# Residual pass of the later FFN weight pieces moved from GpSimd to the Vector engine and interleaved with the prologue chunks

A Trainium2 kernel in raw Bass, reviewed for correctness before it was run.

## The reference

~~~python
import numpy as np
import jax
import jax.numpy as jnp
def _softmax(x, axis=-1):
    return jax.nn.softmax(x, axis=axis)
def _gelu(x):
    return jax.nn.gelu(x, approximate=True)
def _silu(x):
    return jax.nn.silu(x)
def _sigmoid(x):
    return jax.nn.sigmoid(x)
def _layernorm(x, axis=-1, eps=1e-05):
    m = jnp.mean(x, axis=axis, keepdims=True)
    v = jnp.var(x, axis=axis, keepdims=True)
    return (x - m) / jnp.sqrt(v + eps)
def _scatter_add(tgt, idx, src, axis=0):
    return tgt.at[idx].add(src)
def _segment_sum(src, seg, n):
    return jax.ops.segment_sum(src, seg, n)
kernel_name = 'mk_gnn_ffn_d1_gnn_r8_b80fad'
def setup_inputs(seed: int=0):
    np.random.seed(seed)
    _w = jnp.asarray
    def _rec_inputs():
        import jax
        import jax.numpy as jnp
        _gk = jax.random.key(seed)
        x = -0.0003713 + 1 * jax.random.normal(jax.random.fold_in(_gk, 1), (6250, 256), jnp.float32)
        src = jax.random.randint(jax.random.fold_in(_gk, 2), (100000,), 0, 6250, jnp.int32)
        dst = jnp.minimum((6250 * jax.random.uniform(jax.random.fold_in(_gk, 3), (100000,)) ** 2.0).astype(jnp.int32), 49999)
        _o = jnp.argsort(dst, stable=True)
        src = src[_o]
        dst = dst[_o]
        return (x, src, dst)
    x, src, dst = _rec_inputs()
    def _L0_gnn_setup():
        import jax, jax.numpy as jnp
        import numpy as np
        N_NODES = 6250
        N_EDGES = 200000
        IN_FEATS = 256
        HIDDEN = 512
        OUT_FEATS = 256
        EPS = 0.0
        key = jax.random.key(seed)
        ks = jax.random.split(key, 6)
        x = jax.random.normal(ks[0], (N_NODES, IN_FEATS), dtype=jnp.float32)
        edge_row = jax.random.randint(ks[1], (N_EDGES,), 0, N_NODES, dtype=jnp.int32)
        edge_col = jax.random.randint(ks[2], (N_EDGES,), 0, N_NODES, dtype=jnp.int32)
        W1 = jax.random.uniform(ks[3], (IN_FEATS, HIDDEN), dtype=jnp.float32, minval=-1.0 / np.sqrt(IN_FEATS), maxval=1.0 / np.sqrt(IN_FEATS))
        b1 = jnp.zeros((HIDDEN,), dtype=jnp.float32)
        W2 = jax.random.uniform(ks[4], (HIDDEN, OUT_FEATS), dtype=jnp.float32, minval=-1.0 / np.sqrt(HIDDEN), maxval=1.0 / np.sqrt(HIDDEN))
        b2 = jnp.zeros((OUT_FEATS,), dtype=jnp.float32)
        return {'x': x, 'edge_row': edge_row, 'edge_col': edge_col, 'W1': W1, 'b1': b1, 'W2': W2, 'b2': b2}
    _L0_gnn_all = _L0_gnn_setup()
    _L0_gnn_in = {k: v for k, v in _L0_gnn_all.items() if k in ('W1', 'b1', 'W2', 'b2')}
    del _L0_gnn_all
    def _L0_ffn_setup():
        import jax, jax.numpy as jnp
        import numpy as np
        BN_EPS = 0.001
        def _bn(h, g, b, m, v):
            return g * (h - m) * jax.lax.rsqrt(v + BN_EPS) + b
        key = jax.random.key(seed)
        ks = jax.random.split(key, 8)
        B, F, Df = (256, 64, 256)
        E, H, D = (8, 256, 256)
        s1 = 1.0 / np.sqrt(Df)
        s2 = 1.0 / np.sqrt(H)
        return {'x': jax.random.normal(ks[0], (B, F, Df), jnp.float32), 'Wr': jax.random.normal(ks[1], (Df, E), jnp.float32) * s1, 'br': jnp.zeros((E,), jnp.float32), 'W1': jax.random.normal(ks[2], (E, Df, H), jnp.float32) * s1, 'b1': jnp.zeros((E, H), jnp.float32), 'g1': jnp.ones((E, H), jnp.float32), 'be1': jnp.zeros((E, H), jnp.float32), 'm1': jnp.zeros((E, H), jnp.float32), 'v1': jnp.ones((E, H), jnp.float32), 'W2': jax.random.normal(ks[3], (E, H, H), jnp.float32) * s2, 'b2': jnp.zeros((E, H), jnp.float32), 'g2': jnp.ones((E, H), jnp.float32), 'be2': jnp.zeros((E, H), jnp.float32), 'm2': jnp.zeros((E, H), jnp.float32), 'v2': jnp.ones((E, H), jnp.float32), 'Wo': jax.random.normal(ks[4], (E, H, D), jnp.float32) * s2, 'bo': jnp.zeros((E, D), jnp.float32)}
    _L0_ffn_all = _L0_ffn_setup()
    _L0_ffn_in = {k: v for k, v in _L0_ffn_all.items() if k in ('Wr', 'br', 'W1', 'b1', 'g1', 'be1', 'm1', 'v1', 'W2', 'b2', 'g2', 'be2', 'm2', 'v2', 'Wo', 'bo')}
    del _L0_ffn_all
    return {'x': x, 'src': src, 'dst': dst, 'L0_gnn_W1': _L0_gnn_in['W1'], 'L0_gnn_b1': _L0_gnn_in['b1'], 'L0_gnn_W2': _L0_gnn_in['W2'], 'L0_gnn_b2': _L0_gnn_in['b2'], 'L0_ffn_Wr': _L0_ffn_in['Wr'], 'L0_ffn_br': _L0_ffn_in['br'], 'L0_ffn_W1': _L0_ffn_in['W1'], 'L0_ffn_b1': _L0_ffn_in['b1'], 'L0_ffn_g1': _L0_ffn_in['g1'], 'L0_ffn_be1': _L0_ffn_in['be1'], 'L0_ffn_m1': _L0_ffn_in['m1'], 'L0_ffn_v1': _L0_ffn_in['v1'], 'L0_ffn_W2': _L0_ffn_in['W2'], 'L0_ffn_b2': _L0_ffn_in['b2'], 'L0_ffn_g2': _L0_ffn_in['g2'], 'L0_ffn_be2': _L0_ffn_in['be2'], 'L0_ffn_m2': _L0_ffn_in['m2'], 'L0_ffn_v2': _L0_ffn_in['v2'], 'L0_ffn_Wo': _L0_ffn_in['Wo'], 'L0_ffn_bo': _L0_ffn_in['bo']}
def reference(x, src, dst, L0_gnn_W1, L0_gnn_b1, L0_gnn_W2, L0_gnn_b2, L0_ffn_Wr, L0_ffn_br, L0_ffn_W1, L0_ffn_b1, L0_ffn_g1, L0_ffn_be1, L0_ffn_m1, L0_ffn_v1, L0_ffn_W2, L0_ffn_b2, L0_ffn_g2, L0_ffn_be2, L0_ffn_m2, L0_ffn_v2, L0_ffn_Wo, L0_ffn_bo):
    import jax
    import jax.numpy as jnp
    def _L0_gnn_ref(x, edge_row, edge_col, W1, b1, W2, b2):
        import jax, jax.numpy as jnp
        import numpy as np
        N_NODES = 6250
        N_EDGES = 200000
        IN_FEATS = 256
        HIDDEN = 512
        OUT_FEATS = 256
        EPS = 0.0
        agg = jax.ops.segment_sum(x[edge_col], edge_row, num_segments=N_NODES)
        h = agg + (1.0 + EPS) * x
        h = h @ W1 + b1
        out = h @ W2 + b2
        return out
    def _L0_ffn_ref(x, Wr, br, W1, b1, g1, be1, m1, v1, W2, b2, g2, be2, m2, v2, Wo, bo):
        import jax, jax.numpy as jnp
        import numpy as np
        BN_EPS = 0.001
        def _bn(h, g, b, m, v):
            return g * (h - m) * jax.lax.rsqrt(v + BN_EPS) + b
        feat = jnp.mean(x, axis=0)
        w = jax.nn.softmax(feat @ Wr + br, axis=-1)
        h = jnp.einsum('bfd,edh->bfeh', x, W1) + b1
        h = jax.nn.relu(_bn(h, g1, be1, m1, v1))
        h = jnp.einsum('bfeh,ehk->bfek', h, W2) + b2
        h = jax.nn.relu(_bn(h, g2, be2, m2, v2))
        y = jnp.einsum('bfeh,ehd->bfed', h, Wo) + bo
        return jnp.einsum('bfed,fe->bfd', y, w)
    x = x + _L0_gnn_ref(_layernorm(x, axis=-1), src, dst, L0_gnn_W1, L0_gnn_b1, L0_gnn_W2, L0_gnn_b2)
    x = x + _L0_ffn_ref(_layernorm(x, axis=-1)[None], L0_ffn_Wr, L0_ffn_br, L0_ffn_W1, L0_ffn_b1, L0_ffn_g1, L0_ffn_be1, L0_ffn_m1, L0_ffn_v1, L0_ffn_W2, L0_ffn_b2, L0_ffn_g2, L0_ffn_be2, L0_ffn_m2, L0_ffn_v2, L0_ffn_Wo, L0_ffn_bo)[0]
    return x
_drawn_inputs = setup_inputs
def setup_inputs(seed=0):
    import zlib
    import numpy as np
    out = dict(_drawn_inputs(seed))
    spreads = {'L0_gnn_b1': (0.0, 0.1),
     'L0_gnn_b2': (0.0, 0.1),
     'L0_ffn_br': (0.0, 0.398),
     'L0_ffn_b1': (0.0, 0.536),
     'L0_ffn_g1': (1.0, 0.2),
     'L0_ffn_be1': (0.0, 0.544),
     'L0_ffn_m1': (0.0, 0.526),
     'L0_ffn_v1': (1.0, 0.6),
     'L0_ffn_b2': (0.0, 0.381),
     'L0_ffn_g2': (1.0, 0.2),
     'L0_ffn_be2': (0.0, 0.4),
     'L0_ffn_m2': (0.0, 0.391),
     'L0_ffn_v2': (1.0, 0.6),
     'L0_ffn_bo': (0.0, 0.284)}
    factors = {}
    for name, (base, spread) in spreads.items():
        noise = np.random.default_rng([zlib.crc32(name.encode()), seed]).standard_normal(out[name].shape)
        drawn = base * np.exp(spread * noise) if base else spread * noise
        out[name] = jnp.asarray(drawn.astype(out[name].dtype))
    for name, factor in factors.items():
        out[name] = (out[name] * factor).astype(out[name].dtype)
    return out
~~~

## The kernel before

This version passed the check below.

Parts that the change does not touch are left out, as marked.

~~~python
from contextlib import ExitStack
import concourse.bass as bass
from concourse import mybir
F32 = mybir.dt.float32
F16 = mybir.dt.float16
I32 = mybir.dt.int32
ALU = mybir.AluOpType
ACT = mybir.ActivationFunctionType
AX = mybir.AxisListType
ENG = mybir.EngineType
P = 128
N = 6250
D = 256
KD = D // P
HID = 512
KH = HID // P
E_EDGES = 100000
EX = 8
BINS = -(-N // P)
LAST = N - (BINS - 1) * P
NPAD = BINS * P
EP, EF = 125, 800
SW = 1024
NBLK = SW // P
TILES = -(-E_EDGES // P)
BOUND = TILES + BINS - 1
GT = 4
GROUPS = BINS // GT
EPC = 9
PRO = 12
CHUNKS = PRO + EX * (GROUPS - 2) + 2
NENT = EPC * CHUNKS
HE = NENT // 2
NEED = -(-GT * BOUND // BINS)
RW = 12
assert BINS == GROUPS * GT + 1 and NENT >= BOUND and CHUNKS % 2 == 0 and 2 * HE == NENT
assert all(EPC * min(PRO + EX * g + 4, CHUNKS) >= min(NEED * (g + 2), BOUND) for g in range(GROUPS))
assert EPC * (PRO - 3) >= NEED
SLOTS = 2 * EPC
TK_SLOT = (SLOTS * D - NENT) // D
RE = (NENT - SLOTS) // 2
BITS = 13
MASK = (1 << BITS) - 1
KEYBASE = 0x20000000
PADKEY = KEYBASE | (MASK << BITS) | MASK
EPS_LN = 1e-5
EPS_BN = 1e-3
WS = 64.0
BN_NAMES = ["b1", "g1", "be1", "m1", "v1", "b2", "g2", "be2", "m2", "v2"]
def build(nc, x, src, dst, gW1, gb1, gW2, gb2, Wr, br, bn, W1, W2, Wo, bo, out):
    xn_dram = nc.dram_tensor("xn_hilo", (NPAD, 2 * D), F16, kind="Internal").ap()
    xb_dram = nc.dram_tensor("x_plus_bias", (NPAD, D), F32, kind="Internal").ap()
    with ExitStack() as ctx:
        def sb(name, shape, dt):
            return ctx.enter_context(nc.sbuf_tensor(name, shape, dt))
        def ps(name, shape, dt=F32):
            return ctx.enter_context(nc.psum_tensor(name, shape, dt))
        def sem(name):
            return ctx.enter_context(nc.semaphore(name))
# ... lines 60 to 134 left out
        b1c = sb("b1c", [P, KH], F32)
        wst = h2[:].rearrange("p q a k n -> p (q a k n)").bitcast(F32).rearrange(
            "p (s k n) -> p s k n", s=4, k=KD)
        nst = onehot[:].rearrange("p a e n -> p (a e n)")[:, 0:4 * 2 * D].rearrange("p (s d) -> p s d", s=4)
# ... lines 139 to 162 left out
        PA = ps("PA", [P, 2, 512])
        PB = ps("PB", [P, 2, 512])
        PT = ps("PT", [P, 2, 512])
        PN = ps("PN", [P, 2, D])
        PL = ps("PL", [P, 2, D])
        s = {n: sem(n) for n in (
            "edges_in", "x_in", "gnnw_in", "small_in", "consts", "keys", "sorted_step", "turned", "diag",
            "srcf_ready", "counted", "x_summed", "nmean_ready", "x_squared", "var_ready", "xsd_ready", "xrs_ready",
            "xnm_ready", "xb_ready", "xn_ready", "xnhi_ready", "xnlo_ready", "xst_stored", "nst_stored0", "nst_stored1",
            "nst_stored2", "nst_stored3", "xst_stored1", "whi_ready", "wlo_ready",
            "prep_pe", "prep_dve", "prep_act", "firsts", "first_ready", "prep_own", "bn_sqrt", "sched_dve", "sched_pe", "b12_ready",
            "oh_ready", "select", "own", "nmr_ready", "max_ready", "bo_split", "ent_done", "acc_done",
# ... lines 175 to 182 left out
        def GB_ENT(g):
            return min(NEED * (g + 1), NENT) if isinstance(g, int) else g * NEED + NEED
        def thirds(g, e, half=1):
            if isinstance(g, int) and g == GROUPS and e >= 0:
                return 2 * EX * GROUPS + e + 1
            return g * (2 * EX) + (2 * e + half + 1)
        turn_at = []
        block = ctx.enter_context(nc.Block())
        NW = 3 * EX + 1
        def piece(n):
            if n == 3 * EX:
                return Wr.rearrange("(k p) e -> p k e", p=P), EX, wrs[:, :, 0, :], wrs[:, :, 1, :]
# ... lines 195 to 198 left out
        def _(sp):
# ... lines 200 to 213 left out
            sp.dma_start(b2r[:], gb2.rearrange("(a n) -> a n", a=1)).then_inc(s["small_in"], 16)
            with nc.allow_non_contiguous_dma(reason="512 biases, once"):
                sp.dma_start(b1c[:], gb1.rearrange("(c p) -> p c", p=P)).then_inc(s["small_in"], 16)
            def load_weights(pieces):
                for n in pieces:
                    w, width, _, _ = piece(n)
                    if n >= 4:
                        sp.wait_ge(s["whi_ready"], n - 3)
                        sp.wait_ge(s["wlo_ready"], n - 3)
                    sp.dma_start(wst[:, n % 4, :, 0:width], w).then_inc(wst_in[n % 4], 16)
            load_weights(range(W_FIRST + 4))
            for t in range(BINS + LN_LAG):
                if t < BINS:
# ... lines 227 to 229 left out
                if t >= LN_LAG:
# ... lines 231 to 233 left out
                    sp.dma_start(xn_dram[u * P:(u + 1) * P, :], nst[:, u % 4, :]).then_inc(s[f"nst_stored{u % 4}"], 16)
            load_weights(range(W_FIRST + 4, NW))
            sp.wait_ge(s["xst_stored"], 16 * 25)
            sp.wait_ge(s["xst_stored1"], 16 * 24)
# ... lines 238 to 257 left out
            store(1, GT, 1)
            with sp.Fori(1, GROUPS // 2 - 1) as q:
                sp.wait_ge(s["out1"], q * (16 * GT))
                load_x(2 * q + 1, GT, 1)
# ... lines 262 to 264 left out
                store(2 * q + 1, GT, 1)
            sp.wait_ge(s["out1"], 16 * GT * (GROUPS // 2 - 1))
            load_x(GROUPS - 1, GT, 1)
            store(GROUPS - 2, GT, 0)
            sp.wait_ge(s["out0"], 16 * GT * (GROUPS // 2))
            load_x(GROUPS, 1, 0)
            store(GROUPS - 1, GT, 1)
            store(GROUPS, 1, 0)
            sp.wait_ge(s["out0"], 16 * (GT * (GROUPS // 2) + 1))
            sp.wait_ge(s["out1"], 16 * GT * (GROUPS // 2))
        @block.gpsimd
        def _(pool):
            c = [0]
            def step(ins):
                c[0] += 1
                ins.then_inc(s["consts"], 1)
            pool.memset(acc[:, BINS - 1, :], 0.0).then_inc(s["mem0"], 1)
            step(pool.memset(ident[:], 0.0))
            step(pool.iota(pidx[:], pattern=[[0, 1]], base=0, channel_multiplier=1))
            step(pool.iota(iri[:], pattern=[[1, P]], base=0, channel_multiplier=0))
            step(pool.iota(pcoli[:], pattern=[[1, NBLK]], base=0, channel_multiplier=NBLK))
            step(pool.memset(ones[:], 1.0))
            step(pool.memset(epsln[:], EPS_LN))
            step(pool.memset(epsbn[:], EPS_BN))
            step(pool.memset(cnt[:], 0.0))
            step(pool.iota(cbi, pattern=[[P, BINS + 1]], base=0, channel_multiplier=0))
            step(pool.iota(iotk.bitcast(I32), pattern=[[1, NENT]], base=0, channel_multiplier=0))
            pool.wait_ge(s["consts"], 10)
            step(pool.affine_select(out=ident[:], in_=ident[:], compare_op=ALU.not_equal, fill=1.0, base=0,
                                    pattern=[[-1, P]], channel_multiplier=1))
            step(pool.tensor_copy(iota_row[:], iri[:]))
            step(pool.tensor_copy(pcol[:], pcoli[:]))
            step(pool.tensor_copy(bcol[:], pidx[:]))
            step(pool.tensor_copy(tk, iotk.bitcast(I32)))
            step(pool.tensor_copy(cbf, cbi))
            pool.wait_ge(s["consts"], 16)
            step(pool.tensor_copy(iotk, tk))
            step(pool.tensor_scalar(cntb[:], cbf, -1.0, 0.5, ALU.mult, ALU.add))
            split = [0]
            def bias(ins):
                split[0] += 1
                ins.then_inc(s["bo_split"], 1)
                pool.wait_ge(s["bo_split"], split[0])
            high, low = nst[0:3 * EX, 2, 0:D], xst[0:3 * EX, 0, :]
            pool.wait_ge(s["small_in"], 16 * 16)
            bias(pool.tensor_scalar(lowrow[:, 1:2], bcol[0:3 * EX, :], 2 * EX - 0.5, None, ALU.is_gt))
            bias(pool.tensor_scalar(lowrow[:, 0:1], lowrow[:, 1:2], -1.0, 1.0, ALU.mult, ALU.add))
            bias(pool.tensor_copy(high, bosb[:]))
            bias(pool.tensor_tensor(low, bosb[:], high, ALU.subtract))
            bias(pool.tensor_scalar(low, low, lowrow[:, 1:2], None, ALU.mult))
            bias(pool.tensor_scalar(bosb[:], high, lowrow[:, 0:1], None, ALU.mult))
            bias(pool.tensor_tensor(bo3[:], bosb[:], low, ALU.add))
            pool.wait_ge(s["x_summed"], BINS)
            pool.tensor_scalar(nmean[:], sums[:], -1.0 / D, None, ALU.mult).then_inc(s["nmean_ready"], 1)
            def weights_low(pieces):
                for n in pieces:
                    _, width, hi, lo = piece(n)
                    pool.wait_ge(s["whi_ready"], n + 1)
                    pool.tensor_tensor(lo, wst[:, n % 4, :, 0:width], hi, ALU.subtract).then_inc(s["wlo_ready"], 1)
            weights_low(range(W_FIRST))
            pool.wait_ge(s["b12_ready"], 1)
            for t in range(BINS + LN_LAG):
                if t < BINS:
                    if t >= 2:
                        pool.wait_ge(s["xst_stored" if t % 2 == 0 else "xst_stored1"], 16 * (t // 2))
                    pool.tensor_tensor(xst[:, t % 2, :], acc[:, t, :], b12[:], ALU.add).then_inc(s["xb_ready"], 1)
                if t == LN_LAG - 1:
                    pool.wait_ge(s["xrs_ready"], 1)
                    pool.wait_ge(s["nmean_ready"], 1)
                    pool.tensor_tensor(xnm[:], nmean[:], xrs[:], ALU.mult).then_inc(s["xnm_ready"], 1)
                if t >= LN_LAG:
                    u = t - LN_LAG
                    pool.wait_ge(s["xnhi_ready"], u + 1)
                    pool.tensor_tensor(nst[:, u % 4, D:2 * D], acc[:, u, :], nst[:, u % 4, 0:D],
                                       ALU.subtract).then_inc(s["xnlo_ready"], 1)
            weights_low(range(W_FIRST, NW))
            for i in range(4):
                pool.wait_ge(s[f"nst_stored{i}"], 16 * ((BINS - 1 - i) // 4 + 1))
            pool.wait_ge(s["first_ready"], 1)
            for k in range(NENT):
                c, m = divmod(k, EPC)
                if k == TK_SLOT or k == SLOTS:
                    pool.wait_ge(s["ord_ready"], 1)
                if k >= SLOTS:
                    pool.wait_ge(s["ent_done"], k - SLOTS + 1)
                pool.indirect_dma_start(gbuf[:, k % SLOTS, :], None, xn_dram,
                                        bass.IndirectOffsetOnAxis(dsti[:, k:k + 1], 0)).then_inc(gat[k % SLOTS], 16)
        @block.scalar
        def _(act):
            act.wait_ge(s["srcf_ready"], 1)
            act.wait_ge(s["consts"], 18)
            for b in range(BINS + 1):
                if b:
                    act.wait_ge(s["counted"], b)
                nc.scalar.activation(junk[0:EP, :], srcf[0:EP, :], ACT.Sign, bias=cntb[0:EP, b:b + 1],
                                     accum_out=cnt[0:EP, b:b + 1]).then_inc(s["counted"], 1)
            act.wait_ge(s["small_in"], 16 * 16)
            for l in range(2):
                nc.scalar.activation(prw[:, l, 0, :], prm[:, 5 * l + 4, :], ACT.Sqrt,
                                     bias=epsbn[0:2 * EX, :]).then_inc(s["bn_sqrt"], 1)
            act.wait_ge(s["x_in"], 16 * 5)
            jk = junk[:, 0:D]
            for t in range(BINS):
                if t:
                    act.wait_ge(s["x_summed"], t)
                else:
                    act.wait_ge(s["counted"], BINS + 1)
                nc.scalar.activation(jk, acc[:, t, :], ACT.Copy, accum_out=sums[:, t:t + 1]).then_inc(s["x_summed"], 1)
            def weights_high(pieces):
                for n in pieces:
                    _, width, hi, _ = piece(n)
                    act.wait_ge(wst_in[n % 4], 16 * (n // 4 + 1))
                    part = wst[:, n % 4, :, 0:width]
                    nc.scalar.activation(hi, part, ACT.Copy, scale=WS)
                    nc.scalar.activation(part, part, ACT.Copy, scale=WS).then_inc(s["whi_ready"], 1)
            weights_high(range(W_FIRST))
            def prep(ins):
                ins.then_inc(s["prep_act"], 1)
            for c in range(KH):
                prep(nc.scalar.activation(b1b[:, c, :], ones[:], ACT.Copy, scale=b1c[:, c:c + 1]))
            act.wait_ge(s["prep_pe"], 1)
            prep(nc.scalar.activation(w1T.rearrange("p c n -> p (c n)"), PT[:].rearrange("p a n -> p (a n)"), ACT.Copy))
            act.wait_ge(s["prep_pe"], 2)
            prep(nc.scalar.activation(W12[:], PN[:], ACT.Copy))
            prep(nc.scalar.activation(brb[:], PL[:, 1, 0:EX], ACT.Copy))
            nc.scalar.activation(b12[:], PL[:, 0, :], ACT.Copy).then_inc(s["b12_ready"], 1)
            act.wait_ge(s["prep_pe"], 3)
            for l in range(2):
                prep(nc.scalar.activation(bns[:, l, :], PT[:, 0, 32 * l:32 * l + 16], ACT.Copy))
                prep(nc.scalar.activation(bnt[:, l, :], PT[:, 0, 32 * l + 16:32 * l + 32], ACT.Copy))
            act.wait_ge(s["nmean_ready"], 1)
            for t in range(BINS):
                if t:
                    act.wait_ge(s["x_squared"], t)
                else:
                    act.wait_ge(s["x_summed"], BINS)
                nc.scalar.activation(jk, acc[:, t, :], ACT.Square, bias=nmean[:, t:t + 1],
                                     accum_out=sqs[:, t:t + 1]).then_inc(s["x_squared"], 1)
            act.wait_ge(s["x_squared"], BINS)
            nc.scalar.activation(xsd[:], sqs[:], ACT.Sqrt, bias=epsln[:], scale=1.0 / D).then_inc(s["xsd_ready"], 1)
            act.wait_ge(s["xnm_ready"], 1)
            for t in range(BINS):
                act.wait_ge(s["xb_ready"], t + 1)
                nc.scalar.activation(acc[:, t, :], acc[:, t, :], ACT.Identity, bias=xnm[:, t:t + 1],
                                     scale=xrs[:, t:t + 1]).then_inc(s["xn_ready"], 1)
                if t >= 4:
                    act.wait_ge(s[f"nst_stored{t % 4}"], 16 * (t // 4))
                act.wait_ge(s["xn_ready"], t + 1)
                nc.scalar.activation(nst[:, t % 4, 0:D], acc[:, t, :], ACT.Copy).then_inc(s["xnhi_ready"], 1)
            weights_high(range(W_FIRST, NW))
            def rows(g, T):
                act.wait_ge(s["acc_done"], GB_ENT(g))
# ... lines 417 to 477 left out
            act.wait_ge(s["xnlo_ready"], BINS)
            act.wait_ge(s["wlo_ready"], NW)
            rows(0, GT)
            rows_T(0, GT)
# ... lines 482 to 508 left out
            group(0, GT, 0, GT)
            with act.Fori(0, (GROUPS - 4) // 2) as q:
                group(2 * q + 1, GT, 1, GT)
                group(2 * q + 2, GT, 0, GT)
# ... lines 513 to 517 left out
        def _(dve):
            V = nc.vector
# ... lines 520 to 533 left out
            def batch_norm():
# ... lines 535 to 542 left out
                for l in range(2):
                    b_, g_, be_, m_ = [prm[:, 5 * l + i, :] for i in range(4)]
                    own(V.tensor_tensor(prw[:, l, 1, :], prw[:, l, 1, :], g_, ALU.mult), False)
                    own(V.tensor_tensor(prw[:, l, 0, :], b_, m_, ALU.subtract), l == 1)
                own(V.tensor_scalar(prw[:, :, 2, :], prw[:, :, 1, :], 1.0 / WS, None, ALU.mult), False)
                own(V.tensor_tensor(prw[:, :, 3, :], prw[:, :, 0, :], prw[:, :, 1, :], ALU.mult))
# ... lines 549 to 552 left out
            def compare(a_lo, a_hi, o_lo, o_hi):
# ... lines 554 to 556 left out
                dve.wait_ge(s["sorted_step"], cnt_[0])
            def halves(src_, dst_, width, m, mirror):
                a = src_[:, 0:width].rearrange("p (b m) -> p b m", m=m)
                o = dst_[:, 0:width].rearrange("p (b m) -> p b m", m=m)
                h = m // 2
                if mirror:
# ... lines 563 to 569 left out
            def schedule():
# ... lines 571 to 584 left out
                st(V.memset(sm[:, 4:5], 1.0))
                st(V.tensor_tensor(sm[:, 3:4], sm[:, 2:3], sm[:, 1:2], ALU.subtract))
                st(V.scalar_tensor_tensor(out=sm[:, 5:6], in0=sm[:, 3:4], scalar=64.0, in1=bcol[0:BINS, :],
                                          op0=ALU.mult, op1=ALU.add))
                st(V.tensor_scalar(mb[:], ones[0:BINS, 0:BINS], sm[:, 5:6], None, ALU.mult))
                assert nS[0] == SCHED_B
                yield
                dve.wait_ge(s["sched_pe"], 2)
# ... lines 593 to 596 left out
                st(V.tensor_tensor(sm[:, 8:9], sm[:, 6:7], sm[:, 3:4], ALU.add), False)
                st(V.tensor_tensor(sm[:, 9:10], sm[:, 1:2], sm[:, 6:7], ALU.subtract), False)
                st(V.tensor_scalar(Rm[:], iota_row[0:BINS, 0:BINS], sm[:, 7:8], None, ALU.is_equal), False)
                st(V.tensor_scalar(bbc[:], ones[0:BINS, :], bcol[0:BINS, :], None, ALU.mult))
                st(V.tensor_scalar(dbc[:], ones[0:BINS, :], sm[:, 9:10], None, ALU.mult), False)
                st(V.tensor_scalar(Mm[0:BINS, :], iotk[0:BINS, :], sm[:, 6:7], None, ALU.is_ge))
                st(V.scalar_tensor_tensor(out=Mm[0:BINS, :], in0=iotk[0:BINS, :], scalar=sm[:, 8:9],
                                          in1=Mm[0:BINS, :], op0=ALU.is_lt, op1=ALU.mult))
                assert nS[0] == SCHED_M
                yield
                dve.wait_ge(s["sched_pe"], 4)
# ... lines 608 to 612 left out
                st(V.tensor_scalar(bofs[0:1, :, 0:EPC], bk[0:1, :].rearrange("p (c m) -> p c m", m=EPC), float(D),
                                   None, ALU.mult))
                assert nS[0] == SCHED_T
                yield
                dve.wait_ge(s["sched_pe"], 5)
# ... lines 618 to 650 left out
            for level in range(1, 11):
                m = 1 << level
                width = -(-EF // m) * m
                if level == 6:
                    partition_signs()
# ... lines 656 to 661 left out
                while d >= 2:
                    if level == 10 and d == 2:
                        last_step(keyf[cur[0]], keyf[1 - cur[0]], 2)
                    else:
                        halves(keyf[cur[0]], keyf[1 - cur[0]], width, d, d == m)
                    cur[0] = 1 - cur[0]
                    d //= 2
            pieces = schedule()
            for j in range(1, 8):
                for hf in range(2):
# ... lines 672 to 693 left out
                if j in (5, 7):
                    next(pieces)
                o = keyf[1 - cur[0]]
                dve.wait_ge(s["turned"], 4 * (j - 1) + 3)
# ... lines 698 to 711 left out
                if 4 <= j < 7:
                    next(pieces)
            turn_at.append(cnt_[0])
            assert cur[0] == SORTED_IN
            def onehots(c2, par, pair):
                m0, m1 = PAIRS[pair][0], PAIRS[pair][-1] + 1
# ... lines 718 to 788 left out
            def linear_add(g, T, par):
# ... lines 790 to 792 left out
                for i in range(T):
                    own(V.tensor_tensor(xt[:, par, i, :], xt[:, par, i, :], PT[:, i // 2, (i % 2) * D:(i % 2) * D + D],
                                        ALU.add), i == T - 1)
            def statistics(g, T, par, half):
                for i in range(*{0: (0, T // 2), 1: (T // 2, 3 * T // 4), 2: (3 * T // 4, T)}[half]):
                    own(V.bn_stats(stat[:, i, :], xt[:, par, i, :]), i == T - 1)
                if half < 2:
                    return
                own(V.memset(idle[:, 0:1], 0.0), False)
                for i in range(T):
                    ins = V.bn_aggr(mv[:, i, :], stat[:, i, :])
                    if i == T - 1:
                        ins.then_inc(s["var_ready"], 1)
            def shift(g, T):
                dve.wait_ge(s["sd_ready"], g + 1)
                own(V.reciprocal(rstd[:, 0:T], sd[:, 0:T]))
                V.scalar_tensor_tensor(out=nmr[:, 0:T], in0=mv[:, 0:T, 0], scalar=-1.0, in1=rstd[:, 0:T],
                                       op0=ALU.mult, op1=ALU.mult).then_inc(s["nmr_ready"], 1)
            def y_low(g, T, par, k):
                w = T * P
                dve.wait_ge(s["yhi_ready"], g * KD + k + 1)
                V.tensor_tensor(yT[:, par, 1, k, 0:w], PT[:, k, 0:w], yT[:, par, 0, k, 0:w],
                                ALU.subtract).then_inc(s["ylo_ready"], 1)
            def maxima(g, T):
                dve.wait_ge(s["lg_done"], g + 1)
                for i in range(T):
                    own(V.scalar_tensor_tensor(out=lg[:, i, :], in0=PT[:, 0, i * EX:(i + 1) * EX], scalar=1.0 / WS,
                                               in1=brb[:], op0=ALU.mult, op1=ALU.add), i == T - 1)
                own(V.tensor_reduce(mx[:, 0:T], lg[:, 0:T, :], AX.X, ALU.max))
                V.tensor_scalar(nmx[:, 0:T], mx[:, 0:T], -1.0, None, ALU.mult).then_inc(s["max_ready"], 1)
            def router(g, T, par):
                count[0] = g * OWN + ((OWN if T == GT else OWN_LAST) - (T + 3))
                dve.wait_ge(s["ex_ready"], g * GT + T)
                own(V.reciprocal(er[:, 0:T], es[:, 0:T]))
                for i in range(T):
                    own(V.tensor_scalar(wn[:, i, :], ew[:, i, :], er[:, i:i + 1], None, ALU.mult), i == T - 1)
            def router_parts(g, T, par):
                if not first_group(g):
                    dve.wait_ge(s["wT_done"], g)
                own(V.tensor_copy(wh[:, 0:T, :], wn[:, 0:T, :]), False)
                own(V.tensor_scalar(w64[:, par, 0:T, :], wn[:, 0:T, :], 1.0 / WS, None, ALU.mult))
                V.tensor_tensor(w3[:, 0:T, EX:2 * EX], wn[:, 0:T, :], wh[:, 0:T, :], ALU.subtract).then_inc(s["w_ready"], 1)
                for i in (0, 2):
                    V.tensor_copy(w3[:, 0:T, i * EX:(i + 1) * EX], wh[:, 0:T, :]).then_inc(s["w_ready"], 1)
            def biases(g, T, par, half):
                dve.wait_ge(s["bo_done"], g + 1)
                dve.wait_ge(s["y3_added"], thirds(g, 0, half))
                for i in range(2 * half, min(2 * half + 2, T)):
                    ins = V.tensor_tensor(xt[:, par, i, :], xt[:, par, i, :],
                                          PT[:, half, (i % 2) * D:(i % 2) * D + D], ALU.add)
                ins.then_inc(s["bo_added"], 1)
            half_of = [None]
            def lo1(g, e, T, h):
                w = T * P
                dve.wait_ge(s["z1_ready"], g * 2 * EX + 2 * e + h + 1)
                V.tensor_tensor(h1[:, e % 2, 1, h, 0:w], zz[:, 0, h, 0:w], h1[:, e % 2, 0, h, 0:w],
                                ALU.subtract).then_inc(s["lo1_ready"], 1)
            def lo2(g, e, T, h):
                w = T * P
                dve.wait_ge(s["z2_ready"], g * 2 * EX + 2 * e + h + 1)
                V.tensor_tensor(h2[:, e % 2, 1, h, 0:w], zz[:, 1, h, 0:w], h2[:, e % 2, 0, h, 0:w],
                                ALU.subtract).then_inc(s["lo2_ready"], 1)
            def weigh(g, e, T, par, half):
                if T < GT and half:
                    return
                dve.wait_ge(s["l3_done"], thirds(g, e, half))
                if e == 1:
                    dve.wait_ge(s["bo_added"], g * 2 + (half + 1))
                if e == 0:
                    dve.wait_ge(s["own"], (g + 1) * OWN - (OWN - OWN_LAST if T < GT else 0))
                else:
                    dve.wait_ge(s["y3_added"], thirds(g, e - 1, half))
                for i in range(2 * half, min(2 * half + 2, T)):
                    ins = V.scalar_tensor_tensor(out=xt[:, par, i, :], in0=PL[:, i % 2, :], scalar=w64[:, par, i, e:e + 1],
                                                 in1=xt[:, par, i, :], op0=ALU.mult, op1=ALU.add)
                ins.then_inc(s["y3_added"], 1)
            def chunk(c2, par, between=None):
                load_bins(c2, par)
                for pair in range(len(PAIRS)):
                    add_pair(c2, par, pair, True, 2)
                    if between and pair in between:
                        between[pair]()
            chunk(0, 0)
            other_rows()
            chunk(0, 1)
            with dve.Fori(1, PRO // 2 - 2) as c2:
                chunk(c2, 0)
                chunk(c2, 1)
            C2 = PRO // 2 - 2
            chunk(C2, 0)
            chunk(C2, 1, {3: lambda: linear_add(0, GT, 0), 4: lambda: [statistics(0, GT, 0, h) for h in range(3)]})
            chunk(C2 + 1, 0, {0: lambda: shift(0, GT), 3: lambda: y_low(0, GT, 0, 0),
                                  4: lambda: y_low(0, GT, 0, 1)})
            chunk(C2 + 1, 1, {1: lambda: maxima(0, GT)})
            for h in range(2):
                lo1(0, 0, GT, h)
            def group(g, T, par, after, chunks, prev):
                for e in range(EX):
                    c2, cp = PRO // 2 + g * (EX // 2) + e // 2, e % 2
                    has = e < chunks
                    n_g, n_e, n_T = (g, e + 1, T) if e + 1 < EX else (g + 1, 0, after)
                    l_g, l_e, l_T, l_par = (g, e - 1, T, par) if e else (g - 1, EX - 1, prev, 1 - par)
                    nxt = has and (e + 1 < chunks or chunks == EX)
                    if has:
                        load_bins(c2, cp)
                        add_pair(c2, cp, 0, nxt)
                    if n_T:
                        lo1(n_g, n_e, n_T, 0)
                    if after and e == 5:
                        statistics(g + 1, after, 1 - par, 1)
                    if has:
                        add_pair(c2, cp, 1, nxt)
                    if n_T:
                        lo1(n_g, n_e, n_T, 1)
                    if e == 2:
                        biases(g, T, par, 0)
                    if after and e == 5:
                        statistics(g + 1, after, 1 - par, 2)
                    if after and e == 6:
                        y_low(g + 1, after, 1 - par, 0)
                    if after and e == 7:
                        maxima(g + 1, after)
                    if l_T:
                        weigh(l_g, l_e, l_T, l_par, 0)
                    if has:
                        add_pair(c2, cp, 2, nxt)
                    lo2(g, e, T, 0)
                    if e == 2 and T == GT:
                        biases(g, T, par, 1)
                    if after and e == 5:
                        shift(g + 1, after)
                    if after and e == 6:
                        y_low(g + 1, after, 1 - par, 1)
                    if after and e == 4:
                        linear_add(g + 1, after, 1 - par)
                    if has:
                        add_pair(c2, cp, 3, nxt)
                    if e == 0:
                        router(g, T, par)
                    if after and e == 4:
                        statistics(g + 1, after, 1 - par, 0)
                    lo2(g, e, T, 1)
                    if e == 0:
                        router_parts(g, T, par)
                    if has:
                        add_pair(c2, cp, 4, nxt)
                    if l_T:
                        weigh(l_g, l_e, l_T, l_par, 1)
            half_of[0] = None
            group(0, GT, 0, GT, EX, 0)
            with dve.Fori(0, (GROUPS - 4) // 2) as q:
                half_of[0] = q + 1
                group(2 * q + 1, GT, 1, GT, EX, GT)
                group(2 * q + 2, GT, 0, GT, EX, GT)
            group(GROUPS - 3, GT, 1, GT, EX, GT)
            group(GROUPS - 2, GT, 0, GT, 2, GT)
            group(GROUPS - 1, GT, 1, 1, 0, GT)
            group(GROUPS, 1, 0, 0, 0, GT)
            weigh(GROUPS, EX - 1, 1, 0, 0)
        @block.tensor
        def _(pe):
            T_ = nc.tensor
            pa, pb = [x_[:].rearrange("p a n -> p (a n)") for x_ in (PA, PB)]
# ... lines 956 to 992 left out
            for j in range(1, 8):
                warm(pa)
                for hf in range(2):
                    pe.wait_ge(s["sorted_step"], at(next(turn)))
                    for b in range(4 * hf, 4 * hf + 4):
                        last = T_.matmul(pa[:, b * P:(b + 1) * P], keyf[cur][:, b * P:(b + 1) * P], dsg[:, j - 1, :],
# ... lines 999 to 1017 left out
                for hf in range(2):
                    pe.wait_ge(s["sorted_step"], at(next(turn)))
                    for b in range(4 * hf, 4 * hf + 4):
                        last = T_.transpose(pb[:, b * P:(b + 1) * P], keyf[cur][:, b * P:(b + 1) * P], ident[:])
# ... lines 1022 to 1034 left out
            warm(pb)
            pe.wait_ge(s["sorted_step"], next(turn))
            for blk in range(NBLK):
                last = T_.matmul(PL[:, 1, 0:SLOTS], keyf[SORTED_IN][:, blk * P:(blk + 1) * P],
# ... lines 1039 to 1046 left out
            def entries(c2, par, pair, banks=1):
# ... lines 1048 to 1050 left out
                for m in PAIRS[pair]:
# ... lines 1052 to 1056 left out
                    T_.matmul(bank[:, m % 2, :], onehot[:, par, m, :], gbuf[:, k, D:2 * D], start=False,
                              stop=True).then_inc(s["ent_done"], 1)
            def chunk(c2, par, between=None):
                for pair in range(len(PAIRS)):
                    entries(c2, par, pair, 2)
# ... lines 1062 to 1117 left out
            def L2(g, e, T, h):
# ... lines 1119 to 1130 left out
                last.then_inc(s["l2_done"], 1)
            def L3(g, e, T, half):
                if T < GT and half:
                    return
                pe.wait_ge(s["z2_ready"], g * (2 * EX) + (2 * e + 2))
                pe.wait_ge(s["lo2_ready"], g * (2 * EX) + (2 * e + 2))
                if not (isinstance(g, int) and g == 0 and e == 0 and half == 0):
                    pe.wait_ge(s["y3_added"], thirds(g, e, half) - 1)
                for i in range(2 * half, min(2 * half + 2, T)):
                    n = 0
                    for k in range(KD):
# ... lines 1142 to 1145 left out
                last.then_inc(s["l3_done"], 1)
            chunk(0, 0)
            chunk(0, 1)
            with pe.Fori(1, PRO // 2 - 2) as c2:
                chunk(c2, 0)
                chunk(c2, 1)
            C2 = PRO // 2 - 2
            def first_logits():
                pe.wait_ge(s["wlo_ready"], NW)
                logits(0, GT, 0)
            chunk(C2, 0)
            chunk(C2, 1, {1: lambda: rows_T(0, GT), 3: lambda: linear(0, GT)})
            chunk(C2 + 1, 0, {3: lambda: y_T(0, GT)})
            chunk(C2 + 1, 1, {0: first_logits, 1: lambda: L1(0, 0, GT, 0, 0), 2: lambda: L1(0, 0, GT, 0, 1)})
            def group(g, T, par, after, chunks, prev):
                for e in range(EX):
                    c2, cp = PRO // 2 + g * (EX // 2) + e // 2, e % 2
                    has = e < chunks
                    n_g, n_e, n_T, n_par = (g, e + 1, T, par) if e + 1 < EX else (g + 1, 0, after, 1 - par)
# ... lines 1165 to 1197 left out
            group(0, GT, 0, GT, EX, 0)
            with pe.Fori(0, (GROUPS - 4) // 2) as q:
                group(2 * q + 1, GT, 1, GT, EX, GT)
                group(2 * q + 2, GT, 0, GT, EX, GT)
# ... lines 1202 to 1206 left out
IN_RANGE = ("a bin is a sum of at most BINS - 1 ones of the schedule's masks, or the place of the one in a row "
            "of a permutation matrix, whatever the edges are")
PAIRS = [(0, 1), (2, 3), (4, 5), (6, 7), (8,)]
OWN = 4 * GT + 6
OWN_LAST = 4 + 6
SCHED_B = 11
SCHED_M = SCHED_B + 9
SCHED_T = SCHED_M + 5
W_FIRST = 12
WARM_GAP = 10
WARM_N = 10
LN_LAG = 3
PASSES = [(0, 0), (0, 1), (1, 0)]
LOCAL_CUR = 56 % 2
SORTED_IN = (56 + 28 + 70) % 2
def kernel(**inputs):
    import numpy as _np
    import concourse.bacc as _bacc
    from concourse import mybir as _mybir
    from concourse.bass_utils import run_bass_kernel_spmd as _run
    names = ["x", "src", "dst", "L0_gnn_W1", "L0_gnn_b1", "L0_gnn_W2", "L0_gnn_b2", "L0_ffn_Wr", "L0_ffn_br"]
    bn_names = ["L0_ffn_" + n for n in BN_NAMES]
# ... lines 1229 to 1231 left out
    for name in names:
        a = _np.ascontiguousarray(inputs[name])
        arrays[f"in_{name}"] = a
        aps[name] = nc.dram_tensor(f"in_{name}", a.shape, _mybir.dt.from_np(a.dtype), kind="ExternalInput").ap()
    out = nc.dram_tensor("out_0", (NPAD, D), _mybir.dt.float32, kind="ExternalOutput").ap()
# ... lines 1237 to 1240 left out
~~~

## The change

GpSimd computes the low fp16 halves of weight pieces 12 to 24 before it may issue its first gather, so those subtractions stand in front of the whole edge aggregation. The change gives them to the Vector engine, three pieces after `chunk(0, 0)` and up to two before each later prologue chunk, so that the gathers start earlier. The Vector prologue loop becomes a Python loop so that pieces can be dealt out by an iterator. `wlo_ready` still counts finished pieces in order, and an assert checks that the iterator is empty at the end.

~~~diff
--- before.py
+++ after.py
@@ -336,9 +336,8 @@
                     u = t - LN_LAG
                     pool.wait_ge(s["xnhi_ready"], u + 1)
                     pool.tensor_tensor(nst[:, u % 4, D:2 * D], acc[:, u, :], nst[:, u % 4, 0:D],
                                        ALU.subtract).then_inc(s["xnlo_ready"], 1)
-            weights_low(range(W_FIRST, NW))
             for i in range(4):
                 pool.wait_ge(s[f"nst_stored{i}"], 16 * ((BINS - 1 - i) // 4 + 1))
             pool.wait_ge(s["first_ready"], 1)
             for k in range(NENT):
@@ -871,14 +870,26 @@
                 for pair in range(len(PAIRS)):
                     add_pair(c2, par, pair, True, 2)
                     if between and pair in between:
                         between[pair]()
+            def weights_low(pieces):
+                for n in pieces:
+                    _, width, hi, lo = piece(n)
+                    dve.wait_ge(s["whi_ready"], n + 1)
+                    dve.wait_ge(s["wlo_ready"], n)
+                    V.tensor_tensor(lo, wst[:, n % 4, :, 0:width], hi, ALU.subtract).then_inc(s["wlo_ready"], 1)
+            left = iter(range(W_FIRST, NW))
+            def next_weights(count_):
+                weights_low([n for n, _ in zip(left, range(count_))])
             chunk(0, 0)
             other_rows()
+            next_weights(3)
             chunk(0, 1)
-            with dve.Fori(1, PRO // 2 - 2) as c2:
-                chunk(c2, 0)
-                chunk(c2, 1)
+            for c2 in range(1, PRO // 2 - 2):
+                for half in range(2):
+                    next_weights(2)
+                    chunk(c2, half)
+            assert next(left, None) is None
             C2 = PRO // 2 - 2
             chunk(C2, 0)
             chunk(C2, 1, {3: lambda: linear_add(0, GT, 0), 4: lambda: [statistics(0, GT, 0, h) for h in range(3)]})
             chunk(C2 + 1, 0, {0: lambda: shift(0, GT), 3: lambda: y_low(0, GT, 0, 0),
~~~

## The check

The check is the build for the chip, then a run in the instruction-level simulator with its race detector on. The run must end, and the outputs must be finite and agree with the reference within bounds. The ways it can end:

A. it passes
B. a data race: two accesses to the same memory (SBUF, PSUM or DRAM) that nothing orders, a PSUM bank conflict among them
C. a semaphore race: a wait that different increments can meet, or an increment or clear that is not ordered with a wait and can change what the wait sees
D. deadlock or hang: instructions wait on each other for ever, whether the build finds the cycle, the simulator stops, or the run times out
E. NaN or inf turns up in an output or on the way
F. wrong values: finite, but they differ from the reference by more than the check allows
G. a read of memory that was never written or still holds another tile's data, or an access out of bounds
H. the build refuses the kernel: no space, an operand or instruction that the hardware rules do not allow, or a check of the builder such as low-precision accumulation
I. the chip stops the program with an error

## The review, before the run

**Dealing out the pieces.** `W_FIRST` is 12 and `NW = 3 * EX + 1` is 25, so 13 pieces, 12 to 24, must be handled. The call capacity is 3 + 3·2·2 = 15, which is enough on paper. The dealing line is `weights_low([n for n, _ in zip(left, range(count_))])`.

`zip` advances its arguments from left to right. When `range(count_)` runs out, `left` has already given up one more element, and that element is discarded. The calls therefore do this:

- `next_weights(3)` handles 12, 13, 14 and drops 15.
- The first `next_weights(2)` handles 16, 17 and drops 18.
- The second handles 19, 20 and drops 21.
- The third handles 22, 23 and drops 24.
- The remaining three calls find the iterator empty.

`assert next(left, None) is None` holds, because it tests that the iterator is exhausted and not that every piece was emitted. The build gives no warning here.

**`wlo_ready` counts.** GpSimd increments it 12 times for pieces 0 to 11. The Vector engine adds three for 12, 13 and 14, which makes 15. Its next piece is 16, and that needs `dve.wait_ge(s["wlo_ready"], n)`, a wait for 16.

After GpSimd's 12, only the Vector engine increments this semaphore, and it is the engine waiting. The value stays at 15.

**Who else stops.**
- SP loads piece 18 (it needs `wlo_ready` 15), then waits for 16 before piece 19. It never reaches `load_x`.
- ACT converts up to piece 18, then waits on `wst_in[3]` for piece 19.
- PE loses the Vector engine's one-hots and adds after the first two chunks.
- GpSimd runs out of gather slots at `ent_done`.
- Even past that wait, the total would be 12 + 9 = 21. `pe.wait_ge(s["wlo_ready"], NW)` and ACT's matching wait need 25.

**Reaching that point.** Pieces 12 to 14 complete. SP loads 0 to 15 before the layernorm loop, and the load of 15 needs only `wlo_ready` 12, which GpSimd supplies early. ACT runs `weights_high(range(W_FIRST, NW))` after normalising. GpSimd no longer waits for those pieces before its gathers, so `chunk(0, 0)` can finish.

**Staging buffer `wst`.** It has four slots. Piece n is loaded after `whi_ready` and `wlo_ready` reach n−3, so the previous occupant has been read by both engines. Up to the stop, pieces 16, 17 and 18 replace 12, 13 and 14, all consumed. Slot 3 still holds 15 and is not overwritten. No race comes before the stall.

**Two engines on one semaphore.** The first Vector wait is for 12, which exactly the 12 GpSimd increments satisfy. GpSimd adds none after that. The increments are ordered, so there is no semaphore race.

**`wst` aliasing `h2`.** The consumers visible here wait for `wlo_ready` at `NW` before the FFN can write `h2`. Nothing gets that far.

**`nst` aliasing `onehot`.** The moved operation does not touch `nst`.

**Unrolled loop.** `chunk` was already called with integers, as in `chunk(0, 0)` and `chunk(C2, 0)`. The range 1 to 3 matches PE's `Fori(1, PRO // 2 - 2)`, and the chunk order is unchanged.

**Instruction legality and numerics.** The subtraction has the operands GpSimd used, all in SBUF. The Vector engine supports the op, and the result would be the same residual.

**Least trust:** the `zip(left, range(count_))` line together with the wait for `wlo_ready` n. The other order, `zip(range(count_), left)`, would not lose pieces.

Chances: A 2%, B 1%, C 1%, D 94%, E 0.3%, F 0.7%, G 0.3%, H 0.5%, I 0.2%.

Forecast: D

## The result

The version deadlocked.

~~~text
DeadlockException: Deadlock detected!
simulate(): machine quiescent with 26 timeline(s) still parked — deadlock:
  core 0 I-1326: parked on SemWait { wait: SyncWait { sync_type: semaphore, id: 146, ant_name: Some("ent_done"), wait_mode: sem_ge_imm, wait_value: Some(23), wait_reg: None }, receive_overhead_ns: 8 }
  core 0 I-14740: parked on DeviceAcquire { device: Engine { engine: PE, component: WAIT_STAGE }, role: OTHER, parts: DeviceParts { mask: 65535, mode: 0 } }
  core 0 I-14740: parked on SemWait { wait: SyncWait { sync_type: semaphore, id: 147, ant_name: Some("acc_done"), wait_mode: sem_ge_reg, wait_value: None, wait_reg: Some("PE_tmp_14737") }, receive_overhead_ns: 29 }
  core 0 I-14741: parked on DeviceAcquire { device: Engine { engine: PE, component: WAIT_STAGE }, role: OTHER, parts: DeviceParts { mask: 65535, mode: 0 } }
  core 0 I-14743: parked on DeviceAcquire { device: Engine { engine: PE, component: WAIT_STAGE }, role: OTHER, parts: DeviceParts { mask: 65535, mode: 0 } }
  core 0 I-14744: parked on DeviceAcquire { device: Engine { engine: PE, component: WAIT_STAGE }, role: OTHER, parts: DeviceParts { mask: 65535, mode: 0 } }
  core 0 I-14746: parked on DeviceAcquire { device: Engine { engine: PE, component: WAIT_STAGE }, role: OTHER, parts: DeviceParts { mask: 65535, mode: 0 } }
  core 0 I-374: parked on SemWait { wait: SyncWait { sync_type: semaphore, id: 129, ant_name: Some("wlo_ready"), wait_mode: sem_ge_imm, wait_value: Some(16), wait_reg: None }, receive_overhead_ns: 0 }
  core 0 I-5169: parked on SemWait { wait: SyncWait { sync_type: semaphore, id: 181, ant_name: Some("wst_in3"), wait_mode: sem_ge_imm, wait_value: Some(80), wait_reg: None }, receive_overhead_ns: 8 }
  core 0 I-5170: parked on DeviceAcquire { device: Engine { engine: Activation, component: WAIT_STAGE }, role: OTHER, parts: DeviceParts { mask: 65535, mode: 0 } }
  core 0 I-5172: parked on DeviceAcquire { device: Engine { engine: Activation, component: WAIT_STAGE }, role: OTHER, parts: DeviceParts { mask: 65535, mode: 0 } }
  core 0 I-5173: parked on DeviceAcquire { device: Engine { engine: Activation, component: WAIT_STAGE }, role: OTHER, parts: DeviceParts { mask: 65535, mode: 0 } }
  core 0 I-5175: parked on DeviceAcquire { device: Engine { engine: Activation, component: WAIT_STAGE }, role: OTHER, parts: DeviceParts { mask: 65535, mode: 0 } }
  core 0 I-5176: parked on DeviceAcquire { device: Engine { engine: Activation, component: WAIT_STAGE }, role: OTHER, parts: DeviceParts { mask: 65535, mode: 0 } }
[cut]
~~~

## The repair

A later version passed the same check. Against the failing version:

~~~diff
--- before.py
+++ after.py
@@ -873,19 +873,19 @@
                         between[pair]()
             def weights_low(pieces):
                 for n in pieces:
                     _, width, hi, lo = piece(n)
                     dve.wait_ge(s["whi_ready"], n + 1)
                     dve.wait_ge(s["wlo_ready"], n)
                     V.tensor_tensor(lo, wst[:, n % 4, :, 0:width], hi, ALU.subtract).then_inc(s["wlo_ready"], 1)
             left = iter(range(W_FIRST, NW))
             def next_weights(count_):
-                weights_low([n for n, _ in zip(left, range(count_))])
+                weights_low([n for _, n in zip(range(count_), left)])
             chunk(0, 0)
             other_rows()
             next_weights(3)
             chunk(0, 1)
             for c2 in range(1, PRO // 2 - 2):
                 for half in range(2):
                     next_weights(2)
                     chunk(c2, half)
             assert next(left, None) is None
~~~

## Why

**The cause.** The faulty line is `weights_low([n for n, _ in zip(left, range(count_))])`. `zip` asks `left` first. When the range is used up, `left` has already given one more number, which is thrown away.

`left` starts as 12 to 24, since `W_FIRST` is 12 and `NW` is 25. The calls emit 12, 13, 14 and lose 15. Then they emit 16, 17 and lose 18, emit 19, 20 and lose 21, and emit 22, 23 and lose 24. The last three calls emit nothing. `assert next(left, None) is None` passes, because it tests that the iterator is empty and not that 13 pieces were emitted.

**The count.** GpSimd's remaining call, `weights_low(range(W_FIRST))`, raises `wlo_ready` to 12. Pieces 12 to 14 on the Vector engine raise it to 15.

The next call stands in front of `chunk(1, 0)` and starts with piece 16. It passes the `whi_ready` wait, then reaches `dve.wait_ge(s["wlo_ready"], n)` with n = 16.

In code order, the only later increments of this semaphore are in the Vector engine's own stream, behind that wait. The instruction that should have raised it to 16, piece 15, is emitted nowhere. The Vector engine is therefore stuck on a wait that nothing can meet, and the other engines stop behind it.

**The tool's lines.**
- `wst_in3` at 80 is ACT's wait `16 * (n // 4 + 1)` for piece 19, so piece 18 has been converted.
- Piece 19 is not loaded because SP needs `wlo_ready` at n − 3 = 16 first. `I-374` waits for that value. Its number is below those of the GpSimd and ACT entries, and SP's block is written first, so it is probably SP.
- `ent_done` at 23 is GpSimd's wait `k - SLOTS + 1` for gather 40. Gather 39 needed 22, so exactly 22 entries were done: two chunks of 9, and four entries of the third.
- PE is parked on `acc_done`. The Vector engine's accumulations in the third chunk stand behind its own stuck wait.

The Vector engine's wait also asks for 16. It does not appear as a separate line in the printed part of the list, which is cut.

**The repair.** It changes one line, to `zip(range(count_), left)`. The range now ends before `left` is asked, so nothing is lost. The calls emit 12 to 14, then five pairs from 15, 16 to 23, 24, and one empty call. That makes 13 increments, and 12 + 13 = 25 = `NW`, which `first_logits` on PE and ACT's wait need.

This cures the cause: each piece gets its low half, in order. The move to the Vector engine, the unrolled loop, the waits and the assert are unchanged and are not at fault.

Dropping only the `wlo_ready` wait would not have been a cure (not run). Four pieces would still have lacked low halves, and at most 21 increments could have come where 25 are awaited. Piece 16's increment could also have let SP load piece 19 over piece 15, whose low half had not been taken.

**Not settled.** Nothing shown says whether the gathers start earlier, as the change set out to achieve.

## On a chip

On a chip the kernel would hang too, because the missing increment is missing from the instruction stream itself; this has not been run on a chip. The Trainium skill's page "Debugging Trainium Hangs" names an unsatisfiable set of semaphore waits as a cause of kernel hangs, reported after the execute timeout. That the wait is unsatisfiable rests on the kernel's code and the count above.

## The review in hindsight

The review was right, and the deciding step was to run `zip` by hand: "`zip` advances its arguments from left to right." From there it listed the lost pieces 15, 18, 21 and 24, and set 15 increments against a wait for 16. It also saw that the assert tests exhaustion, so the call capacity of 15 for 13 pieces did not reassure it.

Its list of stopped engines agrees with the report: ACT at `wst_in[3]` for piece 19, GpSimd at `ent_done`. SP at `wlo_ready` 16 fits as well, if `I-374` is SP's.

One detail is loose. The review says that "PE loses the Vector engine's one-hots and adds after the first two chunks". The report puts PE four entries into the third chunk and parked on `acc_done`, so the accumulations were what it lacked first. This does not touch the cause or the letter.

## What to carry to other kernels

When work is dealt out in portions from an iterator, write out which items each call emits. `zip(iterator, range(n))` loses one item per call that ends on the range, while `zip(range(n), iterator)` does not. An assert that the iterator is empty does not show that each item was used; count the emitted instructions instead. When a semaphore's producer moves to another engine, add up all its increments against each wait. Look first at a wait whose only remaining producer is the engine that waits.
